# Output projection of the GNN layer computed untransposed in post0, with the transpose stage removed, and a reordered prologue and step schedule

A Trainium2 kernel in Tile, reviewed for correctness before it was run.

## The reference

~~~python
import numpy as np
import jax
import jax.numpy as jnp
def _softmax(x, axis=-1):
    return jax.nn.softmax(x, axis=axis)
def _gelu(x):
    return jax.nn.gelu(x, approximate=True)
def _silu(x):
    return jax.nn.silu(x)
def _sigmoid(x):
    return jax.nn.sigmoid(x)
def _layernorm(x, axis=-1, eps=1e-5):
    m = jnp.mean(x, axis=axis, keepdims=True)
    v = jnp.var(x, axis=axis, keepdims=True)
    return (x - m) / jnp.sqrt(v + eps)
def _scatter_add(tgt, idx, src, axis=0):
    return tgt.at[idx].add(src)
def _segment_sum(src, seg, n):
    return jax.ops.segment_sum(src, seg, n)
kernel_name = 'mk_adj_preln_d2_adj_64_eb52b3'
def setup_inputs(seed: int = 0):
    np.random.seed(seed)
    _w = jnp.asarray
    def _rec_inputs():
        import jax
        import jax.numpy as jnp
        _gk = jax.random.key(seed)
        x = -0.006082 + 1.001 * jax.random.normal(jax.random.fold_in(_gk, 1), (128, 128, 64), jnp.float32)
        _a = jax.random.bernoulli(jax.random.fold_in(_gk, 2), 0.0625, (128, 128, 128))
        _a = jnp.logical_or(_a, jnp.swapaxes(_a, -1, -2))
        _a = jnp.logical_or(_a, jnp.eye(128, dtype=bool))
        _af = _a.astype(jnp.float32)
        _af = _af * jax.random.uniform(jax.random.fold_in(_gk, 3), (128, 128, 128), jnp.float32, 0.05, 4.42607)
        adj = _af
        return x, adj
    x, adj = _rec_inputs()
    def _L0_gnn_setup():
        import jax, jax.numpy as jnp
        import numpy as np
        key = jax.random.key(seed)
        ks = jax.random.split(key, 6)
        B, N, F, H, O = (2, 512, 64, 192, 64)
        x = jax.random.normal(ks[0], (B, N, F), dtype=jnp.float32)
        adj = jax.random.normal(ks[1], (B, N, N), dtype=jnp.float32)
        W1 = jax.random.normal(ks[2], (2 * F, H), dtype=jnp.float32) * (1.0 / np.sqrt(2 * F))
        b1 = jax.random.normal(ks[3], (H,), dtype=jnp.float32) * 0.02
        W2 = jax.random.normal(ks[4], (H, O), dtype=jnp.float32) * (1.0 / np.sqrt(H))
        b2 = jax.random.normal(ks[5], (O,), dtype=jnp.float32) * 0.02
        return {'x': x, 'adj': adj, 'W1': W1, 'b1': b1, 'W2': W2, 'b2': b2}
    _L0_gnn_all = _L0_gnn_setup()
    _L0_gnn_in = {k: v for k, v in _L0_gnn_all.items() if k in ('W1', 'b1', 'W2', 'b2', )}
    del _L0_gnn_all
    def _L1_gnn_setup():
        import jax, jax.numpy as jnp
        import numpy as np
        B, N, F_IN, F_OUT = (32, 2048, 64, 64)
        key = jax.random.key(seed)
        k1, k2, k3 = jax.random.split(key, 3)
        vertices = jax.random.normal(k1, (B, N, F_IN), dtype=jnp.float32)
        g_mat = jax.random.uniform(k2, (B, N, N), dtype=jnp.float32)
        W = jax.random.normal(k3, (F_OUT, F_IN), dtype=jnp.float32) * (1.0 / np.sqrt(F_IN))
        return {'vertices': vertices, 'g_mat': g_mat, 'W': W}
    _L1_gnn_all = _L1_gnn_setup()
    _L1_gnn_in = {k: v for k, v in _L1_gnn_all.items() if k in ('W', )}
    del _L1_gnn_all
    return {
        "x": x,
        "adj": adj,
        "L0_gnn_W1": _L0_gnn_in["W1"],
        "L0_gnn_b1": _L0_gnn_in["b1"],
        "L0_gnn_W2": _L0_gnn_in["W2"],
        "L0_gnn_b2": _L0_gnn_in["b2"],
        "L1_gnn_W": _L1_gnn_in["W"],
    }
def reference(x, adj, L0_gnn_W1, L0_gnn_b1, L0_gnn_W2, L0_gnn_b2, L1_gnn_W):
    import jax
    import jax.numpy as jnp
    def _L0_gnn_ref(x, adj, W1, b1, W2, b2):
        import jax, jax.numpy as jnp
        import numpy as np
        F = x.shape[-1]
        mask = (adj > 0.0).astype(x.dtype)
        W1a, W1b = (W1[:F], W1[F:])
        xj_proj = x @ W1a
        diff = x[:, :, None, :] - x[:, None, :, :]
        h = jax.nn.relu(xj_proj[:, :, None, :] + diff @ W1b + b1)
        hm = jnp.einsum('bjkh,bjk->bjh', h, mask)
        deg = jnp.sum(mask, axis=-1)
        return hm @ W2 + deg[..., None] * b2
    def _L1_gnn_ref(vertices, g_mat, W):
        import jax, jax.numpy as jnp
        import numpy as np
        B, N, F_IN, F_OUT = (32, 2048, 64, 64)
        agg = jnp.einsum('bnm,bmf->bnf', g_mat, vertices)
        out = jnp.einsum('bnf,of->bno', agg, W)
        return out
    h = jnp.maximum(_layernorm(x, axis=-1), 0.0)
    x = x + _L0_gnn_ref(h, adj, L0_gnn_W1, L0_gnn_b1, L0_gnn_W2, L0_gnn_b2)
    h = jnp.maximum(_layernorm(x, axis=-1), 0.0)
    x = x + _L1_gnn_ref(h, adj, L1_gnn_W)
    return x
_drawn_inputs = setup_inputs
def setup_inputs(seed=0):
    import zlib
    import numpy as np
    out = dict(_drawn_inputs(seed))
    spreads = {}
    factors = {}
    for name, (base, spread) in spreads.items():
        noise = np.random.default_rng([zlib.crc32(name.encode()), seed]).standard_normal(out[name].shape)
        drawn = base * np.exp(spread * noise) if base else spread * noise
        out[name] = jnp.asarray(drawn.astype(out[name].dtype))
    for name, factor in factors.items():
        out[name] = (out[name] * factor).astype(out[name].dtype)
    return out
~~~

## The kernel before

This version passed the check below.

Parts that the change does not touch are left out, as marked.

~~~python
from contextlib import ExitStack
import concourse.bass as bass
import concourse.tile as tile
from concourse import mybir
from concourse.masks import make_identity
from concourse._compat import with_exitstack
F32 = mybir.dt.float32
BF16 = mybir.dt.bfloat16
I32 = mybir.dt.int32
AF = mybir.ActivationFunctionType
ALU = mybir.AluOpType
AX = mybir.AxisListType
PSUM = bass.MemoryType.PSUM
BIG = 128.0
def dense_path(tc, x, adj, W1, b1, W2, b2, W, out):
    nc = tc.nc
    B, N, F = x.shape
    H = W1.shape[1]
    O = W2.shape[1]
    P = 128
    HC = H // 2
    NJ = 4
    EPS = 1e-5
    with ExitStack() as ctx:
        const = ctx.enter_context(tc.tile_pool(name="dconst", bufs=1))
        work = ctx.enter_context(tc.tile_pool(name="dwork", bufs=2))
        ps = ctx.enter_context(tc.tile_pool(name="dps", bufs=2, space=PSUM))
        ident = const.tile([P, P], F32, tag="dident", name="dident")
        make_identity(nc, ident)
        eps = const.tile([P, 1], F32, tag="deps", name="deps")
        nc.gpsimd.memset(eps, EPS)
        wa = const.tile([F, H], F32, tag="dwa", name="dwa")
        wb = const.tile([F, H], F32, tag="dwb", name="dwb")
        w2 = const.tile([HC, 2, O], F32, tag="dw2", name="dw2")
        b1c = const.tile([HC, 2], F32, tag="db1", name="db1")
        b2s = const.tile([P, O], F32, tag="db2", name="db2")
        wl = const.tile([O, F], F32, tag="dwl", name="dwl")
        wlt = const.tile([F, O], F32, tag="dwlt", name="dwlt")
# ... lines 39 to 44 left out
        pw = ps.tile([F, O], F32, tag="dsm", name="dpw")
        nc.tensor.transpose(pw, wl, ident[0:O, 0:O])
        nc.vector.tensor_copy(wlt, pw)
        def norm(src, tag):
            sm = work.tile([P, 1], F32, tag="dsmm", name=f"dsm{tag}")
            nc.vector.tensor_reduce(sm, src, AX.X, ALU.add)
            mean = work.tile([P, 1], F32, tag="dmean", name=f"dmean{tag}")
            nc.vector.tensor_scalar(mean, sm, 1.0 / F, None, ALU.mult)
            xc = work.tile([P, F], F32, tag="dxc", name=f"dxc{tag}")
            nc.vector.tensor_scalar(xc, src, mean, None, ALU.subtract)
            sq = work.tile([P, F], F32, tag="dsq", name=f"dsq{tag}")
            nc.vector.tensor_tensor(sq, xc, xc, ALU.mult)
            vs = work.tile([P, 1], F32, tag="dvs", name=f"dvs{tag}")
            nc.vector.tensor_reduce(vs, sq, AX.X, ALU.add)
            sd = work.tile([P, 1], F32, tag="dsd", name=f"dsd{tag}")
            nc.scalar.activation(sd, vs, AF.Sqrt, bias=eps, scale=1.0 / F)
            rs = work.tile([P, 1], F32, tag="drs", name=f"drs{tag}")
            nc.vector.reciprocal(rs, sd)
            h = work.tile([P, F], F32, tag=f"dh{tag}", name=f"dh{tag}")
            nc.vector.tensor_scalar(h, xc, rs, 0.0, ALU.mult, ALU.max)
            return h
        with tc.For_i(0, B, 1) as b:
            xt = work.tile([P, F], F32, tag="dx", name="dx")
            nc.sync.dma_start(xt, x[bass.ds(b, 1)].rearrange("b n f -> n (b f)"))
            at = work.tile([P, N], F32, tag="dadj", name="dadj")
            nc.sync.dma_start(at, adj[bass.ds(b, 1)].rearrange("b j k -> j (b k)"))
            mask = work.tile([P, N], F32, tag="dmask", name="dmask")
            nc.vector.tensor_scalar(mask, at, 0.0, None, ALU.is_gt)
            h = norm(xt, "a")
            pt = ps.tile([P, P], F32, tag="dsm", name="dpt")
            nc.tensor.transpose(pt[0:F, :], h, ident)
            hT = work.tile([F, N], F32, tag="dhT", name="dhT")
            nc.vector.tensor_copy(hT, pt[0:F, :])
            pt2 = ps.tile([P, P], F32, tag="dsm", name="dpt2")
            nc.tensor.transpose(pt2, at, ident)
            aT = work.tile([P, N], F32, tag="daT", name="daT")
            nc.vector.tensor_copy(aT, pt2)
            mT = work.tile([P, N], F32, tag="dmT", name="dmT")
            nc.vector.tensor_scalar(mT, aT, 0.0, None, ALU.is_gt)
            Aq, Cq, hm = [], [], []
            for c in range(2):
                hs = slice(c * HC, (c + 1) * HC)
                pa = ps.tile([P, P], F32, tag="dsm", name=f"dpa{c}")
                nc.tensor.matmul(pa[0:HC, :], wa[:, hs], hT, start=True, stop=False)
                nc.tensor.matmul(pa[0:HC, :], wb[:, hs], hT, start=False, stop=True)
                a = work.tile([HC, N], F32, tag=f"dA{c}", name=f"dA{c}")
                nc.vector.tensor_scalar(a, pa[0:HC, :], b1c[:, c : c + 1], None, ALU.add)
                pc = ps.tile([P, P], F32, tag="dsm", name=f"dpc{c}")
                nc.tensor.matmul(pc[0:HC, :], wb[:, hs], hT, start=True, stop=True)
                cc = work.tile([HC, N], F32, tag=f"dC{c}", name=f"dC{c}")
# ... lines 95 to 97 left out
                hm.append(work.tile([HC, N], F32, tag=f"dhm{c}", name=f"dhm{c}"))
            for jb in range(N // NJ):
                mk = ps.tile([HC, NJ, N], F32, tag="dmk", name=f"dmk{jb}")
                for i in range(NJ):
                    j = jb * NJ + i
                    nc.tensor.matmul(
                        mk[:, i, :],
                        ident[:, j : j + 1].to_broadcast([P, HC]),
                        mask,
                        start=True,
                        stop=True,
                    )
                js = slice(jb * NJ, (jb + 1) * NJ)
                for c in range(2):
                    t = work.tile([HC, NJ, N], F32, tag="dt", name=f"dt{jb}_{c}")
# ... lines 113 to 121 left out
                    )
                    nc.vector.tensor_reduce(hm[c][:, js], t, AX.X, ALU.add)
            py = ps.tile([P, O], F32, tag="dy", name="dpy")
            for c in range(2):
                nc.tensor.matmul(py, hm[c], w2[:, c, :], start=c == 0, stop=False)
            nc.tensor.matmul(py, mT, b2s, start=False, stop=True)
            x1 = work.tile([P, F], F32, tag="dx1", name="dx1")
            nc.vector.tensor_tensor(x1, py, xt, ALU.add)
            h2 = norm(x1, "b")
            pg = ps.tile([P, P], F32, tag="dsm", name="dpg")
            nc.tensor.matmul(pg[0:F, :], h2, aT, start=True, stop=True)
            ag = work.tile([F, N], F32, tag="dag", name="dag")
            nc.vector.tensor_copy(ag, pg[0:F, :])
            po = ps.tile([P, O], F32, tag="dy", name="dpo")
            nc.tensor.matmul(po, ag, wlt, start=True, stop=True)
            ot = work.tile([P, O], F32, tag="dot", name="dot")
            nc.vector.tensor_tensor(ot, po, x1, ALU.add)
            nc.sync.dma_start(out[bass.ds(b, 1)].rearrange("b n o -> n (b o)"), ot)
@with_exitstack
# ... lines 141 to 151 left out
):
    nc = tc.nc
    def mm(*args, **kw):
        return tc.keep_in_program_order(nc.tensor.matmul(*args, **kw))
    def tp(*args, **kw):
        return tc.keep_in_program_order(nc.tensor.transpose(*args, **kw))
    class Engine:
# ... lines 159 to 161 left out
        def __getattr__(self, name):
# ... lines 163 to 166 left out
            return call
    vec, act, pool, sp = (Engine(e) for e in (nc.vector, nc.scalar, nc.gpsimd, nc.sync))
    B, N, F = x.shape
    H = W1.shape[1]
    O = W2.shape[1]
    P = 128
    G = 4
    NG = B // G
    D = 6
    E = 128
    Q = 4
    QN = N // Q
    JH = 64
    ND = D * JH
# ... lines 181 to 183 left out
    EPS = 1e-5
    assert N == P and F == 64 and O == F and C1 == 64 and B == NG * G
    flag = ctx.enter_context(tc.tile_pool(name="flag", bufs=1))
    ovf = flag.tile([P, G], F32, tag="ovf", name="ovf")
    vec.memset(ovf, 0.0)
    ovi = flag.tile([1, 1], I32, tag="ovi", name="ovi")
    with ExitStack() as main:
        const = main.enter_context(tc.tile_pool(name="const", bufs=1))
        loads = main.enter_context(tc.tile_pool(name="loads", bufs=2))
        grp = main.enter_context(tc.tile_pool(name="grp", bufs=2))
        one = main.enter_context(tc.tile_pool(name="one", bufs=1))
        tmp = main.enter_context(tc.tile_pool(name="tmp", bufs=2))
        ps_g = main.enter_context(tc.tile_pool(name="ps_g", bufs=3, space=PSUM))
        ps_m = main.enter_context(tc.tile_pool(name="ps_m", bufs=2, space=PSUM))
        def gtile(name):
            return ps_g.tile([P, 2, 512], F32, tag="g", name=name)
        def mtile(name):
            return ps_m.tile([P, 512], F32, tag="m", name=name)
        eps = const.tile([P, 1], F32, tag="eps", name="eps")
        pool.memset(eps, EPS)
        first = const.tile([P, 1], F32, tag="first", name="first")
        act.activation(first, eps, AF.Sqrt)
        w2bd = const.tile([P, 2, O], F32, tag="w2bd", name="w2bd")
        vec.memset(w2bd, 0.0)
        wl1 = const.tile([P, P], F32, tag="wl1", name="wl1")
        vec.memset(wl1, 0.0)
        ident = const.tile([P, P], F32, tag="ident", name="ident")
        make_identity(nc, ident)
        id64 = const.tile([P, 4], F32, tag="id64", name="id64")
        vec.tensor_tensor(id64, ident[:, 0:4], ident[:, F : F + 4], ALU.add)
        ones = const.tile([P, P], F32, tag="ones", name="ones")
        pool.memset(ones, 1.0)
        oneb = const.tile([P, P], BF16, tag="oneb", name="oneb")
        vec.memset(oneb, 1.0)
        upper = const.tile([P, P], F32, tag="upper", name="upper")
        pool.affine_select(
            upper, ones, pattern=[[1, P]], base=0, channel_multiplier=-1,
            compare_op=ALU.is_gt, fill=0.0,
        )
        trib = const.tile([P, P], BF16, tag="trib", name="trib")
        vec.scalar_tensor_tensor(trib, ident, BIG, upper, ALU.mult, ALU.add)
        triq = const.tile([P, P], BF16, tag="triq", name="triq")
        vec.memset(triq, 0.0)
        for q in range(Q):
            s = slice(q * QN, (q + 1) * QN)
            vec.tensor_copy(triq[s, s], trib[s, s])
        triq3 = tmp.tile([P, Q, 3, QN], BF16, tag="u0", name="triq3", bufs=1)
# ... lines 231 to 234 left out
        iov = const.tile([P, E], F32, tag="iov", name="iov")
        pool.iota(
            iov, pattern=[[1, E]], base=0, channel_multiplier=0,
            allow_small_or_imprecise_dtypes=True,
        )
        rks = const.tile([P, D, G * N], BF16, tag="rks", name="rks")
        for i in range(D):
            pool.memset(rks[:, i], float(i) + BIG)
        mident = const.tile([P, P], F32, tag="mident", name="mident")
        identb = const.tile([P, P], BF16, tag="identb", name="identb")
        id32 = const.tile([P, QN], F32, tag="id32", name="id32")
        id3 = const.tile([P, QN], BF16, tag="id3", name="id3")
        upb = const.tile([P, P], BF16, tag="upb", name="upb")
        ioe = const.tile([P, E], F32, tag="ioe", name="ioe")
        def constants():
            vec.tensor_scalar(mident, ident, -1.0, None, ALU.mult)
            vec.tensor_copy(identb, ident)
            vec.tensor_reduce(
                id32, ident.rearrange("p (q j) -> p j q", q=Q), AX.X, ALU.add
            )
            vec.tensor_copy(id3, id32)
            vec.tensor_copy(upb, upper)
            vec.tensor_scalar(ioe, iov, BIG, None, ALU.add)
        w1 = const.tile([P, 2, H], F32, tag="w1", name="w1")
        w2a = const.tile([C0, O], F32, tag="w2a", name="w2a")
        w2h = const.tile([C0, O], F32, tag="w2h", name="w2h")
        wl1t = const.tile([P, P], F32, tag="wl1t", name="wl1t")
        b2s = const.tile([P, O], F32, tag="b2s", name="b2s")
        b1c = const.tile([P, 1], F32, tag="b1c", name="b1c")
        bias = const.tile([P, H + O], F32, tag="bias", name="bias")
        wp = const.tile([P, 2 * H + O], F32, tag="wp", name="wp")
        wab = wp[:, H : 2 * H]
        biasp = const.tile([P, H + O], BF16, tag="biasp", name="biasp")
        def weight_loads():
            act.dma_start(w2a, W2[0:C0, :])
            act.dma_start(b1c, b1[0:C0].unsqueeze(1))
            act.dma_start(bias[:, 0:H], b1.unsqueeze(0).to_broadcast([P, H]))
            act.dma_start(b2s, b2.unsqueeze(0).to_broadcast([P, O]))
            for p in range(2):
                s = slice(p * F, (p + 1) * F)
                sp.dma_start(w1[s], W1.rearrange("(t f) h -> f t h", t=2))
        def weight_loads2():
            for p in range(2):
                s = slice(p * F, (p + 1) * F)
                sp.dma_start(w2bd[s, p, :], W2[C0:H, :])
                sp.dma_start(wl1[s, s], W)
        b1x = tmp.tile([P, P], F32, tag="qj", name="b1x", bufs=1)
        wT = one.tile([P, P], F32, tag="wT", name="wT")
        def weights_a():
            vec.tensor_scalar(w2h, w2a, 0.5, None, ALU.mult)
            vec.tensor_copy(b1x, b1c.to_broadcast([P, P]))
        def weights_b():
            pb = mtile("pb")
            mm(pb[:, 0:O], b1x, w2h, start=True, stop=True)
            vec.tensor_tensor(wab, w1[:, 0], w1[:, 1], ALU.add)
            pw = mtile("pw")
            tp(pw[:, 0:P], wab[:, 0:C0], ident)
            vec.tensor_tensor(bias[:, H : H + O], pb[:, 0:O], b2s, ALU.add)
            vec.tensor_scalar(wp[:, 0:H], w1[:, 1], -1.0, None, ALU.mult)
            vec.tensor_copy(wT, pw[:, 0:P])
            pc = mtile("pc")
            mm(pc[:, 0:O], wT, w2h, start=True, stop=True)
            return pc
        def weights_c(pc):
            left = bias
            for i in range(3):
                pt = one.tile([P, H + O], BF16, tag=f"bp{i}", name=f"bp{i}")
                vec.tensor_copy(pt, left)
                if i == 0:
                    vec.tensor_scalar(biasp, pt, id64[:, i : i + 1], None, ALU.mult)
                    vec.tensor_copy(wp[:, 2 * H : 2 * H + O], pc[:, 0:O])
                else:
                    vec.scalar_tensor_tensor(
                        biasp, pt, id64[:, i : i + 1], biasp, ALU.mult, ALU.add
                    )
                if i < 2:
                    nxt = one.tile([P, H + O], F32, tag=f"br{i}", name=f"br{i}")
                    vec.tensor_tensor(nxt, left, pt, ALU.subtract)
                    left = nxt
        def weights_d():
            pl = mtile("pl")
            tp(pl[:, 0:P], wl1, ident)
            vec.tensor_copy(wl1t, pl[:, 0:P])
        groups: dict[int, dict] = {}
        def bc(t, n, axis):
            shape = list(t.shape)
            shape.insert(axis, n)
            return t.unsqueeze(axis).to_broadcast(shape)
        def norm_a(src, u):
            st = tmp.tile([P, G, 6], F32, tag="st", name=f"st{u}")
            mv = tmp.tile([P, G, 2], F32, tag="mv", name=f"mv{u}")
# ... lines 326 to 330 left out
        def norm_b(src, mv, to, u):
            sd = tmp.tile([P, G], F32, tag="sd", name=f"sd{u}")
            sq = act.activation(sd, mv[:, :, 1], AF.Sqrt, bias=eps)
            if u == "a1":
                tc.keep_in_program_order(sq)
            rs = tmp.tile([P, G], F32, tag="rs", name=f"rs{u}")
            vec.reciprocal(rs, sd)
            mr = tmp.tile([P, G], F32, tag="mr", name=f"mr{u}")
            vec.scalar_tensor_tensor(mr, mv[:, :, 0], -1.0, rs, ALU.mult, ALU.mult)
            for b in range(G):
                act.activation(
                    to(b), src[:, b, :], AF.Relu, bias=mr[:, b : b + 1], scale=rs[:, b : b + 1]
                )
        def load(g):
            d = groups[g] = {}
            d["x"] = loads.tile([P, G, F], F32, tag="x", name=f"x{g}", bufs=3)
            sp.dma_start(d["x"], x[g * G : (g + 1) * G].rearrange("b n f -> n b f"))
            d["adj"] = loads.tile([P, G, N], F32, tag="adj", name=f"adj{g}")
            sp.dma_start(d["adj"], adj[g * G : (g + 1) * G].rearrange("b j k -> j b k"))
        def pre_adj(g):
            d = groups[g]
            pt = mtile(f"pt{g}")
            for b in range(G):
                tp(pt[:, b * N : (b + 1) * N], d["adj"][:, b, :], ident)
            d["adjT"] = grp.tile([P, G, N], F32, tag="adjT", name=f"adjT{g}", bufs=3)
            act.activation(
                d["adjT"].rearrange("k b j -> k (b j)"), pt, AF.Copy
            )
            d["maskT"] = grp.tile([P, G, N], BF16, tag="maskT", name=f"maskT{g}")
# ... lines 360 to 362 left out
        def pre_norm(g):
            d = groups[g]
            d["h"] = tmp.tile([P, 2, 2, F], F32, tag="h", name=f"h{g}", bufs=1)
            norm_b(d["x"], d["mv"], lambda b: d["h"][:, b % 2, b // 2, :], f"a{g}")
        def pre_rank(g):
            d = groups[g]
            pq = mtile(f"pq{g}")
            mm(
                pq, triq, d["maskT"].rearrange("k b j -> k (b j)"), start=True, stop=True
            )
            d["qs"] = grp.tile([P, G, N], BF16, tag="qs", name=f"qs{g}")
            qf = d["qs"].rearrange("k b j -> k (b j)")
            act.activation(qf, pq, AF.Copy)
            d["ov"] = grp.tile([P, G, N], BF16, tag="ov", name=f"ov{g}")
            vec.tensor_scalar(d["ov"], d["qs"], float(D) + BIG, None, ALU.is_ge)
        def pre_slots(g, first, last):
            d = groups[g]
            if first == 0:
                d["S"] = one.tile([P, D, G * N], BF16, tag="S", name=f"S{g}")
            n = last - first
            vec.tensor_tensor(
                d["S"][:, first:last], bc(d["qs"].rearrange("k b j -> k (b j)"), n, 1),
                rks[:, first:last], ALU.is_equal,
            )
            if last < D:
                return
            d["S3"] = grp.tile([K3, Q, D, G * N], BF16, tag="S3", name=f"S3{g}")
# ... lines 390 to 395 left out
        def first_ranks(g, qp):
            d = groups[g]
            pk = gtile(f"pk{g}_{qp}")
            if qp == 0:
                d["q3"] = tmp.tile([K3, Q, G * N], BF16, tag="T", name=f"q3{g}", bufs=3)
# ... lines 401 to 407 left out
        def first_slots(g, q):
            d = groups[g]
            if "S3" not in d:
                d["S3"] = grp.tile([K3, Q, D, G * N], BF16, tag="S3", name=f"S3{g}")
# ... lines 412 to 414 left out
        def pre_hT(g):
# ... lines 416 to 423 left out
            d["hT"] = tmp.tile([P, 2, N], F32, tag="hT", name=f"hT{g}", bufs=1)
# ... lines 425 to 427 left out
        def pre_count(g):
# ... lines 429 to 437 left out
            d["dn"] = grp.tile([P, 2, G], F32, tag="dn", name=f"dn{g}")
            vec.tensor_copy(d["dn"].rearrange("j t b -> j (t b)"), pd[:, 0 : 2 * G])
            d["ns"] = grp.tile([P, G], F32, tag="ns", name=f"ns{g}")
# ... lines 441 to 443 left out
            d["half"] = tmp.tile([P, G], F32, tag="half", name=f"half{g}")
# ... lines 445 to 447 left out
            d["nb"] = tmp.tile([P, G], BF16, tag="nb", name=f"nb{g}")
            vec.tensor_copy(d["nb"], pd[:, G : 2 * G])
        def pre_proj(g, r):
            d = groups[g]
            if r == 0:
                d["ca"] = grp.tile([P, 3, 2, G, H], BF16, tag="ca", name=f"ca{g}")
                d["z"] = grp.tile([P, G, H], F32, tag="z", name=f"z{g}")
                d["e"] = grp.tile([P, G, O], F32, tag="e", name=f"e{g}", bufs=3)
# ... lines 456 to 473 left out
            rest = tmp.tile([P, 2, 2, H], F32, tag="rest", name=f"rest{g}_{r}")
# ... lines 475 to 495 left out
            def add_x():
                pool.tensor_tensor(d["e"], d["e"], d["x"], ALU.add)
            if g == 0:
                vec.tensor_tensor(rest, x, parts[0], ALU.subtract)
# ... lines 500 to 503 left out
            second()
            third(pool)
            if r == 1:
                add_x()
        def pre_stack(g):
            d = groups[g]
            d["k3"] = grp.tile([K3, Q, 2, G, H], BF16, tag="k3", name=f"k3{g}")
            order = [(part, q) for part in range(3) for q in range(Q)]
# ... lines 512 to 518 left out
        def pre_edge_a(g):
            d = groups[g]
            pv = mtile(f"pv{g}")
            mm(pv[:, 0:G], upb, d["nb"], start=True, stop=True)
            mm(pv[:, G : 2 * G], oneb, d["nb"], start=True, stop=True)
            vec.tensor_tensor(ovf, ovf, pv[:, G : 2 * G], ALU.max)
            mid = tmp.tile([P, G], F32, tag="mid", name=f"mid{g}")
            vec.tensor_tensor(mid, d["half"], pv[:, 0:G], ALU.subtract)
            d["et"] = tmp.tile([P, G, E], F32, tag="et", name=f"et{g}", bufs=1)
            for b in range(G):
                act.activation(d["et"][:, b, :], iov, AF.Abs, bias=mid[:, b : b + 1])
        def pre_place(g):
            d = groups[g]
            pj = mtile(f"pj{g}")
            for b in range(G):
                mm(
                    pj[:, b * N : (b + 1) * N], d["ov"][:, b, :], trib,
                    start=b == 0, stop=False, skip_group_check=True,
                )
            mm(
                pj.rearrange("j (b k) -> j b k", b=G), upb, bc(d["nb"], N, 2),
                start=False, stop=True, skip_group_check=True,
            )
            d["qj"] = tmp.tile([P, G, N], BF16, tag="qj", name=f"qj{g}", bufs=1)
            act.activation(d["qj"].rearrange("j b k -> j (b k)"), pj, AF.Copy)
        def pre_edge_b(g):
            d = groups[g]
            for b in range(G):
                act.activation(
                    d["et"][:, b, :], d["et"][:, b, :], AF.Relu, bias=d["half"][:, b : b + 1]
                )
            d["R"] = grp.tile([P, G, E], BF16, tag="R", name=f"R{g}")
            act.activation(d["R"], d["et"], AF.Relu, bias=ones[:, 0:1], scale=-1.0)
        def pre_edge_c(g):
            d = groups[g]
            pr = mtile(f"prt{g}")
            for b in range(G):
                mm(
                    pr[:, b * N : (b + 1) * N], d["R"][:, b, :], identb, start=True, stop=True
                )
            d["RT"] = grp.tile([P, G, N], F32, tag="RT", name=f"RT{g}")
            act.activation(d["RT"].rearrange("e b j -> e (b j)"), pr, AF.Copy)
        def pre_edge_d(g):
            d = groups[g]
            pg = mtile(f"pgq{g}")
            for b in range(G):
                mm(
                    pg[:, b * E : (b + 1) * E], d["qj"][:, b, :], d["R"][:, b, :],
                    start=True, stop=True,
                )
            d["S2"] = grp.tile([P, G, E], BF16, tag="S2", name=f"S2{g}")
# ... lines 570 to 572 left out
        def edge_x(g, r):
            d = groups[g]
            if r == 0:
                d["X"] = grp.tile([P, G, H], F32, tag="X", name=f"X{g}", bufs=1)
            px = mtile(f"px{g}_{r}")
            for p in range(2):
                b = 2 * p + r
                for t, one_hot in enumerate(("S2", "R")):
                    for i in range(3):
                        mm(
                            px[:, p * H : (p + 1) * H], d[one_hot][:, b, :], d["ca"][:, i, t, b],
                            start=t + i == 0, stop=t + i == 3,
                        )
            pxv = px[:, 0 : 2 * H].rearrange("e (p u) -> e p u", p=2)
            act.activation(d["X"][:, r::2, 0:C0], pxv[:, :, 0:C0], AF.Abs)
            act.activation(d["X"][:, r::2, C0:H], pxv[:, :, C0:H], AF.Relu)
        def slot_sum(g):
            d = groups[g]
            d["hs"] = tmp.tile([P, G, N], F32, tag="hs", name=f"hs{g}", bufs=1)
            for p in range(2):
                bs = slice(2 * p, 2 * p + 2)
                pool.tensor_tensor(
                    d["hs"][:, bs], d["hm0"][:, 0, bs], d["hm0"][:, 1, bs], ALU.add
                )
        def edge_sum(g):
            d = groups[g]
            ph = mtile(f"pe0{g}")
            for b in range(G):
                o = ph[:, b * N : (b + 1) * N]
                mm(o, d["X"][:, b, 0:C0], d["RT"][:, b, :], start=True, stop=False)
                mm(o, d["z"][:, b, 0:C0], mident, start=False, stop=False)
                for i in range(3):
                    mm(
                        o, d["ca"][:, i, 0, b, 0:C0], d["maskT"][:, b, :],
                        start=False, stop=i == 2,
                    )
            d["u0"] = tmp.tile([P, G, N], F32, tag="u0", name=f"u0{g}", bufs=1)
            vec.tensor_tensor(
                d["u0"], ph.rearrange("h (b j) -> h b j", b=G), d["hs"], ALU.add
            )
        def edge_sum1(g):
            d = groups[g]
            ph = mtile(f"pe1{g}")
            for i, (l, m) in enumerate((("X", "RT"), ("z", None))):
                for b in (0, 2, 1, 3):
                    p, r = b // 2, b % 2
                    mm(
                        ph[p * C1 : (p + 1) * C1, r * N : (r + 1) * N], d[l][:, b, C0:H],
                        d[m][:, b, :] if m else mident, start=i + r == 0, stop=i == 1,
                        skip_group_check=True,
                    )
            d["u1"] = tmp.tile([P, 2, N], F32, tag="u1", name=f"u1{g}", bufs=1)
            vec.tensor_tensor(
                d["u1"], ph[:, 0 : 2 * N].rearrange("h (r j) -> h r j", r=2), d["hm1"], ALU.add
            )
        def post0(g):
            d = groups[g]
            py = mtile(f"py{g}")
            d["py"] = py
            for p in range(2):
                s = slice(p * O, (p + 1) * O)
                mm(
                    py[s, 0 : 2 * N], w2h,
                    d["u0"][:, 2 * p : 2 * p + 2].rearrange("h r j -> h (r j)"),
                    start=True, stop=False, skip_group_check=True,
                )
            w = w2bd.rearrange("h p o -> h (p o)")
            mm(
                py[:, 0 : 2 * N], w, d["u1"].rearrange("h r j -> h (r j)"),
                start=False, stop=True, skip_group_check=True,
            )
            d["ys"] = tmp.tile([P, 2, N], F32, tag="ys", name=f"ys{g}", bufs=1)
            act.activation(
                d["ys"].rearrange("p r j -> p (r j)"), py[:, 0 : 2 * N], AF.Copy
            )
        def post1(g):
            d = groups[g]
            pt = mtile(f"pty{g}")
            for r in range(2):
                tp(pt[:, r * N : (r + 1) * N], d["ys"][:, r], ident)
            d["x1"] = grp.tile([P, G, F], F32, tag="x1", name=f"x1{g}")
            vec.tensor_tensor(
                d["x1"].rearrange("j (p r) o -> j r p o", p=2),
                pt[:, 0 : 2 * N].rearrange("j (r p o) -> j r p o", r=2, p=2),
                d["e"].rearrange("j (p r) o -> j r p o", p=2),
                ALU.add,
            )
            d["mv"] = norm_a(d["x1"], f"b{g}")
        def post2(g):
            d = groups[g]
            d["h2"] = tmp.tile([P, G, F], F32, tag="h2", name=f"h2{g}", bufs=1)
            norm_b(d["x1"], d["mv"], lambda b: d["h2"][:, b, :], f"b{g}")
        def post3(g):
            d = groups[g]
            pg = mtile(f"pga{g}")
            for b in (0, 2, 1, 3):
                p, r = b // 2, b % 2
                mm(
                    pg[p * F : (p + 1) * F, r * N : (r + 1) * N], d["h2"][:, b], d["adjT"][:, b],
                    start=True, stop=True,
                )
            d["agg"] = tmp.tile([P, 2, N], F32, tag="agg", name=f"agg{g}", bufs=1)
            act.activation(
                d["agg"].rearrange("p r n -> p (r n)"), pg[:, 0 : 2 * N], AF.Copy
            )
        def post4(g):
            d = groups.pop(g)
            po = mtile(f"po{g}")
            por = po[:, 0 : G * O].rearrange("j (p r o) -> j r p o", p=2, r=2)
            for r in range(2):
                mm(por[:, r], d["agg"][:, r], wl1t, start=True, stop=True)
            ot = tmp.tile([P, G, O], F32, tag="ot", name=f"ot{g}", bufs=1)
            vec.tensor_tensor(
                ot, po[:, 0 : G * O].rearrange("j (b o) -> j b o", b=G), d["x1"], ALU.add
            )
            sp.dma_start(out[g * G : (g + 1) * G].rearrange("b n o -> n b o"), ot)
        class Job:
            def __init__(self, g, kind, b, jh, qp):
                self.g, self.kind, self.b, self.jh, self.qp = g, kind, b, jh, qp
                self.gt = gtile(f"g{g}_{kind}_{b}_{jh}_{qp}")
                if kind == 0:
                    self.parts = [(b, slice(0, C0), slice(0, P))]
                else:
                    self.parts = [
                        (2 * p + b, slice(C0, H), slice(p * C1, (p + 1) * C1)) for p in range(2)
                    ]
            def cols(self, rows, i):
                return self.gt[rows, i, 0:ND].rearrange("h (d j) -> h d j", d=D)
            def fill(self):
                d = groups[self.g]
                j0 = self.jh * JH
                for i in range(2):
                    q = 2 * self.qp + i
                    for b, us, rows in self.parts:
                        mm(
                            self.cols(rows, i), d["k3"][:, q, 0, b, us],
                            d["S3"][:, q, :, b * N + j0 : b * N + j0 + JH],
                            start=True, stop=False, skip_group_check=True,
                        )
                for w in range(2):
                    for i in range(2):
                        for b, us, rows in self.parts:
                            mm(
                                self.cols(rows, i)[:, :, w * QN : (w + 1) * QN],
                                d["k3"][:, 2 * self.jh + w, 1, b, us], bc(id3[0:K3, :], D, 1),
                                start=False, stop=w == 1, skip_group_check=True,
                            )
            def drain(self):
                g, b, jh, qp = self.g, self.b, self.jh, self.qp
                d = groups[g]
                js = slice(jh * JH, (jh + 1) * JH)
                if self.kind == 0:
                    if "hm0" not in d:
                        d["hm0"] = grp.tile([P, 2, G, N], F32, tag="hm0", name=f"hm0{g}")
                    vec.tensor_reduce(
                        d["hm0"][:, qp, b, js],
                        self.gt[:, :, 0:ND].rearrange("h i (d j) -> h j i d", d=D),
                        AX.XY, ALU.add, apply_absolute_value=True,
                    )
                    return
                key = f"T{b}_{jh}"
                if key not in d:
                    d[key] = tmp.tile([P, 2, 2 * D, JH], F32, tag="T", name=f"{key}_{g}", bufs=3)
                    d[key + "n"] = 0
                act.activation(
                    d[key][:, qp].rearrange("h (i d) j -> h i d j", i=2),
                    self.gt[:, :, 0:ND].rearrange("h i (d j) -> h i d j", d=D),
# ... lines 740 to 743 left out
                for n in (D, D // 2):
                    pool.tensor_tensor(t[:, qp, 0:n], t[:, qp, 0:n], t[:, qp, n : 2 * n], ALU.add)
                if d[key + "n"] == 2:
                    if "hm1" not in d:
                        d["hm1"] = grp.tile([P, 2, N], F32, tag="hm1", name=f"hm1{g}")
                    n = D // 2
                    pool.tensor_tensor(t[:, 0, 0:n], t[:, 0, 0:n], t[:, 1, 0:n], ALU.add)
                    pool.tensor_tensor(t[:, 0, 0], t[:, 0, 0], t[:, 0, 1], ALU.add)
                    pool.tensor_tensor(d["hm1"][:, b, js], t[:, 0, 0], t[:, 0, 2], ALU.add)
        AHEAD = {
            0: (pre_adj,),
            2: (pre_norm, pre_hT,),
            3: (pre_rank, lambda g: pre_slots(g, 0, 2),),
            4: (lambda g: pre_slots(g, 2, 4),),
            5: (pre_count,),
            6: (lambda g: pre_slots(g, 4, D),),
            7: (lambda g: pre_proj(g, 0),),
            9: (pre_edge_a,),
            12: (lambda g: pre_proj(g, 1), pre_stack,),
            19: (pre_edge_b,),
            20: (pre_place,),
            21: (pre_edge_c,),
            23: (pre_edge_d,),
        }
        OWN = {
            14: (lambda g: edge_x(g, 0),),
            15: (lambda g: edge_x(g, 1),),
        }
        BEHIND = {
            0: (slot_sum,),
            1: (edge_sum,),
            4: (edge_sum1,),
            8: (post0,),
            10: (post1,),
            15: (post2,),
            16: (post3,),
            19: (post4,),
        }
        ORDER = []
        for r in range(2):
            for jh in range(2):
                ORDER += [(0, b, jh, qp) for b in (r, 2 + r) for qp in range(2)]
                ORDER += [(1, r, jh, qp) for qp in range(2)]
        T = len(ORDER)
# ... lines 788 to 798 left out
        ORDERL = []
# ... lines 800 to 802 left out
        load(0)
        weight_loads()
        groups[0]["mv"] = norm_a(groups[0]["x"], "a0")
        weights_a()
        pre_adj(0)
        pre_norm(0)
        pc = weights_b()
        load(1)
        weight_loads2()
        pre_hT(0)
        first_ranks(0, 0)
        weights_c(pc)
        constants()
        pre_rank(0)
        pre_count(0)
        steps = [pre_proj(0, 0), pre_proj(0, 1)]
        for (zs, es, second, third, add_x), engine in zip(steps, (pool, vec)):
            if engine is vec:
                first_slots(0, 0)
            second()
            third(engine)
        pre_stack(0)
        first_ranks(0, 1)
        first_slots(0, 1)
        for zs, es, second, third, add_x in steps:
            zs()
            es()
        add_x()
        first_slots(0, 2)
        pre_adj(1)
        pre_norm(1)
        first_slots(0, 3)
        Engine.held = False
        early = {(f, 1) for f in (pre_adj, pre_norm)}
        FIRST = {
            2: pre_edge_a, 4: pre_place, 6: lambda g: weights_d(), 7: pre_edge_b, 9: pre_edge_d, 10: pre_edge_c
        }
        for g in range(NG):
# ... lines 841 to 854 left out
        om = one.tile([P, 1], F32, tag="om", name="om")
        vec.tensor_reduce(om, ovf, AX.X, ALU.max)
        vec.tensor_scalar(ovi, om[0:1, :], float(E), None, ALU.is_gt)
    over = nc.values_load(ovi[0:1, 0:1], min_val=0, max_val=1)
    with tc.If(over > 0):
        dense_path(tc, x, adj, W1, b1, W2, b2, W, out)
_INS = ["x", "adj", "L0_gnn_W1", "L0_gnn_b1", "L0_gnn_W2", "L0_gnn_b2", "L1_gnn_W"]
_OUTS = [((128, 128, 64), "float32")]
def kernel(**inputs):
# ... lines 864 to 867 left out
    from concourse.bass_utils import run_bass_kernel_spmd as _run
    nc = _bacc.Bacc("TRN2", target_bir_lowering=False, num_devices=1)
    arrays, args = {}, []
    for name in _INS:
        a = _np.ascontiguousarray(inputs[name])
        arrays[f"in_{name}_dram"] = a
        args.append(nc.dram_tensor(f"in_{name}_dram", a.shape, _mybir.dt.from_np(a.dtype), kind="ExternalInput").ap())
    for i, (shape, dtype) in enumerate(_OUTS):
        dt = _mybir.dt.from_np(_np.dtype(dtype))
        args.append(nc.dram_tensor(f"out_{i}_dram", shape, dt, kind="ExternalOutput").ap())
# ... lines 878 to 883 left out
~~~

## The change

The second-layer projection used to produce its result with features on partitions, copy it to SBUF and transpose it back through the tensor engine. The new post0 makes u0 and u1 the stationary operands and the weights the moving ones. The projection then lands with nodes on partitions and is added straight to e, which removes two transposes, one ScalarE copy, one PSUM tile and the post1 stage. Prologue work (the rks fills, constants, pre_rank, pre_count) and several per-step jobs are moved so that the engines wait less at start-up and between jobs.

~~~diff
--- before.py
+++ after.py
@@ -237,17 +237,17 @@
             iov, pattern=[[1, E]], base=0, channel_multiplier=0,
             allow_small_or_imprecise_dtypes=True,
         )
         rks = const.tile([P, D, G * N], BF16, tag="rks", name="rks")
-        for i in range(D):
-            pool.memset(rks[:, i], float(i) + BIG)
         mident = const.tile([P, P], F32, tag="mident", name="mident")
         identb = const.tile([P, P], BF16, tag="identb", name="identb")
         id32 = const.tile([P, QN], F32, tag="id32", name="id32")
         id3 = const.tile([P, QN], BF16, tag="id3", name="id3")
         upb = const.tile([P, P], BF16, tag="upb", name="upb")
         ioe = const.tile([P, E], F32, tag="ioe", name="ioe")
         def constants():
+            for i in range(D):
+                pool.memset(rks[:, i], float(i) + BIG)
             vec.tensor_scalar(mident, ident, -1.0, None, ALU.mult)
             vec.tensor_copy(identb, ident)
             vec.tensor_reduce(
                 id32, ident.rearrange("p (q j) -> p j q", q=Q), AX.X, ALU.add
@@ -627,36 +627,23 @@
             )
         def post0(g):
             d = groups[g]
             py = mtile(f"py{g}")
-            d["py"] = py
-            for p in range(2):
-                s = slice(p * O, (p + 1) * O)
-                mm(
-                    py[s, 0 : 2 * N], w2h,
-                    d["u0"][:, 2 * p : 2 * p + 2].rearrange("h r j -> h (r j)"),
+            for b in range(G):
+                mm(
+                    py[:, b * O : (b + 1) * O], d["u0"][:, b], w2h,
                     start=True, stop=False, skip_group_check=True,
                 )
+            pyr = py[:, 0 : G * O].rearrange("j (p r o) -> j r p o", p=2, r=2)
             w = w2bd.rearrange("h p o -> h (p o)")
-            mm(
-                py[:, 0 : 2 * N], w, d["u1"].rearrange("h r j -> h (r j)"),
-                start=False, stop=True, skip_group_check=True,
-            )
-            d["ys"] = tmp.tile([P, 2, N], F32, tag="ys", name=f"ys{g}", bufs=1)
-            act.activation(
-                d["ys"].rearrange("p r j -> p (r j)"), py[:, 0 : 2 * N], AF.Copy
-            )
-        def post1(g):
-            d = groups[g]
-            pt = mtile(f"pty{g}")
             for r in range(2):
-                tp(pt[:, r * N : (r + 1) * N], d["ys"][:, r], ident)
+                mm(
+                    pyr[:, r], d["u1"][:, r], w,
+                    start=False, stop=True, skip_group_check=True,
+                )
             d["x1"] = grp.tile([P, G, F], F32, tag="x1", name=f"x1{g}")
             vec.tensor_tensor(
-                d["x1"].rearrange("j (p r) o -> j r p o", p=2),
-                pt[:, 0 : 2 * N].rearrange("j (r p o) -> j r p o", r=2, p=2),
-                d["e"].rearrange("j (p r) o -> j r p o", p=2),
-                ALU.add,
+                d["x1"], py[:, 0 : G * O].rearrange("j (b o) -> j b o", b=G), d["e"], ALU.add
             )
             d["mv"] = norm_a(d["x1"], f"b{g}")
         def post2(g):
             d = groups[g]
@@ -752,13 +739,12 @@
                     pool.tensor_tensor(d["hm1"][:, b, js], t[:, 0, 0], t[:, 0, 2], ALU.add)
         AHEAD = {
             0: (pre_adj,),
             2: (pre_norm, pre_hT,),
-            3: (pre_rank, lambda g: pre_slots(g, 0, 2),),
-            4: (lambda g: pre_slots(g, 2, 4),),
+            3: (pre_rank, lambda g: pre_slots(g, 0, 2), lambda g: pre_slots(g, 2, 4),),
             5: (pre_count,),
-            6: (lambda g: pre_slots(g, 4, D),),
-            7: (lambda g: pre_proj(g, 0),),
+            6: (lambda g: pre_proj(g, 0),),
+            8: (lambda g: pre_slots(g, 4, D),),
             9: (pre_edge_a,),
             12: (lambda g: pre_proj(g, 1), pre_stack,),
             19: (pre_edge_b,),
             20: (pre_place,),
@@ -766,17 +752,16 @@
             23: (pre_edge_d,),
         }
         OWN = {
             14: (lambda g: edge_x(g, 0),),
-            15: (lambda g: edge_x(g, 1),),
+            17: (lambda g: edge_x(g, 1),),
         }
         BEHIND = {
             0: (slot_sum,),
             1: (edge_sum,),
             4: (edge_sum1,),
             8: (post0,),
-            10: (post1,),
-            15: (post2,),
+            14: (post2,),
             16: (post3,),
             19: (post4,),
         }
         ORDER = []
@@ -805,17 +790,15 @@
         groups[0]["mv"] = norm_a(groups[0]["x"], "a0")
         weights_a()
         pre_adj(0)
         pre_norm(0)
+        constants()
         pc = weights_b()
         load(1)
         weight_loads2()
         pre_hT(0)
         first_ranks(0, 0)
         weights_c(pc)
-        constants()
-        pre_rank(0)
-        pre_count(0)
         steps = [pre_proj(0, 0), pre_proj(0, 1)]
         for (zs, es, second, third, add_x), engine in zip(steps, (pool, vec)):
             if engine is vec:
                 first_slots(0, 0)
@@ -823,8 +806,10 @@
             third(engine)
         pre_stack(0)
         first_ranks(0, 1)
         first_slots(0, 1)
+        pre_rank(0)
+        pre_count(0)
         for zs, es, second, third, add_x in steps:
             zs()
             es()
         add_x()
~~~

## The check

The check is the build for the chip, then a run in the instruction-level simulator with its race detector on. The run must end, and the outputs must be finite and agree with the reference within bounds. The ways it can end:

A. it passes
B. a data race: two accesses to the same memory (SBUF, PSUM or DRAM) that nothing orders, a PSUM bank conflict among them
C. a semaphore race: a wait that different increments can meet, or an increment or clear that is not ordered with a wait and can change what the wait sees
D. deadlock or hang: instructions wait on each other for ever, whether the build finds the cycle, the simulator stops, or the run times out
E. NaN or inf turns up in an output or on the way
F. wrong values: finite, but they differ from the reference by more than the check allows
G. a read of memory that was never written or still holds another tile's data, or an access out of bounds
H. the build refuses the kernel: no space, an operand or instruction that the hardware rules do not allow, or a check of the builder such as low-precision accumulation
I. the chip stops the program with an error

## The review, before the run

**PSUM bits in post0 (least trust).** `py` is one `mtile`, `[P, 512]` F32, which is exactly one 2 KiB bank. The new loop issues four matmuls into it: `py[:, b * O : (b + 1) * O], d["u0"][:, b], w2h, start=True, stop=False`. Each output covers all 128 partitions and 64 columns.

The Trainium skill's page "PSUM — Partial Sum Buffer" says that a starting matmul clears the written-bits of the whole bank on every quadrant it writes. It leaves the data alone and sets bits only on its own columns. Tracing `py`:

- b=0: bits set on columns 0–63.
- b=1: everything cleared, then 64–127 set.
- b=2: everything cleared, then 128–191 set.
- b=3: everything cleared, then 192–255 set. Columns 0–191 hold data with clear bits.

Then `mm(pyr[:, r], d["u1"][:, r], w, start=False, ...)` runs.

- r=0 writes columns 0–63 and 128–191. The bits are clear, so it overwrites.
- r=1 writes 64–127 (clear, overwrites) and 192–255 (set, adds).

Graphs b=0, 1 and 2 of every group lose `u0 @ w2h`, and only b=3 is right. That is 96 of 128 graphs. The lost term carries 128 of the 192 hidden channels, summed over about 16 neighbours, so the error is large and flows through x1, the norm and the aggregation.

`tc.keep_in_program_order` fixes this order, so scheduling cannot rescue it. `skip_group_check=True` turns off the simulator's group check that might have objected.

The unchanged code shows that the simulator clears bank-wide. `pre_place` uses `start=b == 0`, and `edge_sum1` uses `start=i + r == 0`. Both rely on one start clearing columns that it does not write, and both passed. `edge_sum` may start once per b because each chain closes before the next begins. The old post0 had two starts, but on partitions 0–63 and 64–127, which are disjoint quadrants. `start=b == 0` would have been correct here.

**Could the dense path hide it?** It rewrites `out` only if an overflow count exceeds E=128. At about 12% density the expected count is roughly 85–90 per graph, so it should not run.

**Shapes and layout: safe.** The (p r o) index is (2p+r)·64+o = b·64+o. `u1` holds graph 2p+r at partitions p·64. `w2bd` is block diagonal, so `pyr[:, r]` receives the right pair. The split output against a flat 128-column moving operand already appears in post4. The add to `d["e"]` has matching `[P, 4, 64]` shapes and one PSUM input.

**Constants: safe.** `constants()` now runs before `weights_b`. Its inputs `ident`, `upper` and `iov` are written earlier. The `rks` fill precedes the visible reader, `pre_slots`.

**pre_rank(0) and pre_count(0) moved later.** They still precede `zs()` and `es()`. The tiles that `pre_proj` holds across this stretch must be gtiles: `rest` is `[P, 2, 2, H]`, 768 columns per partition, too wide for an mtile. Two gtiles plus the one for `first_ranks(0, 1)` fit in three slots. The mtile pair stays free for `pq` and `pd`, so no slot cycle appears. A hidden eager use of `ns` inside `pre_proj` is a small remaining doubt.

**Schedule: safe.** `S` has one slot, but its three writes stay in order at steps 3, 3 and 8, well before the next group. `X` has one slot; its last read is `edge_sum1` at step 4 and its next first write is at step 14. `mv` for the behind group lives from step 8 to 14, within two slots. post2 (14), post3 (16) and post4 (19) stay ordered.

**Races, semaphores, uninitialised reads.** Tile generates all waits, and the tensor add reads `py` after the last matmul. Every column read, 0–255, has been written. Nothing produces NaN, since eps still guards the norm.

**Build.** Left-out code could still name `post1` or `d["py"]`. This is unlikely, because the tail probably walks the BEHIND table.

Chances: A 3%, B 1%, C 0.5%, D 2%, E 0.5%, F 90%, G 1%, H 1.5%, I 0.5%.
Forecast: F.

## The result

The version gave wrong values.

~~~text
output 0 (128, 128, 64): relative error 5.269e-01 (under 2e-2 is asked for); farthest at (100, 71, 2): 46.97032165527344 for -59.53203582763672
~~~

## Why

**The fault.** It is in the new `post0`. All four graphs of a group share one tile, `py = mtile(f"py{g}")`. It is `[P, 512]` F32, one full 2 KiB PSUM bank. The first loop opens four accumulation groups in that bank before any is closed:

`py[:, b * O : (b + 1) * O], d["u0"][:, b], w2h,` with `start=True, stop=False, skip_group_check=True`.

A starting matmul clears the written-bits of the whole bank on every 32-partition quadrant it writes, not only those of its own columns. Each of these four writes all 128 partitions, so each clears the bits of the columns before it. The data stays in place.

- After b=0, columns 0–63 are marked.
- After b=1, only 64–127 are marked.
- After b=2, only 128–191 are marked.
- After b=3, only 192–255 are marked.

The second loop then adds the `u1` part into `pyr[:, r]` with `start=False`. By `"j (p r o) -> j r p o"`, r=0 covers graphs 0 and 2, and r=1 covers graphs 1 and 3. A matmul without start adds where the bit is set and overwrites where it is clear. Graphs 0, 1 and 2 therefore keep only `u1 @ w2bd` and lose `u0 @ w2h`. Graph 3 gets its sum. `mm` wraps each of these matmuls in `tc.keep_in_program_order`, so this order is fixed.

`x1` is then wrong for three graphs in four, and so are its norm, the aggregation and the output. The values stay finite, which gives a relative error of 5.269e-01 against 2e-2. The farthest element is in graph 100 = 25·4 + 0, which is b=0 of its group and so one of the graphs predicted to be wrong.

**Why the earlier version was right.** The old `post0` also had two starts, but on `py[s, 0 : 2 * N]` with s = partitions 0–63 and 64–127. Those are different quadrants, so neither start cleared the other's bits. Moving the graphs from partitions to columns of one bank removed that protection.

**Repair (not run).** In the `u0` loop write `start=b == 0`. The b=0 matmul then clears the bank. The matmuls for b=1, 2 and 3 find clear bits, overwrite their own disjoint columns and set the bits. Both `u1` matmuls then add everywhere. This cures the arithmetic rather than silencing a check. `pre_place` uses the same form (`start=b == 0, stop=False, skip_group_check=True`) and was in the version that passed.

**Lines that by reading play no part.** These are the moved `rks` fills, the earlier `constants()`, the later `pre_rank(0)` and `pre_count(0)`, the changed step numbers, and the plain add of `py` to `d["e"]`.

**Not settled.** No repaired version was run, and only the farthest element is given. Neither the correctness of the b=3 graphs nor the absence of a second, smaller error is shown. The size 0.527 was not derived.

## On a chip

Yes, the chip would give wrong numbers too, without any error. The Trainium skill's page "PSUM — Partial Sum Buffer" reports as measured on trn2 that a second start in the same bank and quadrant clears the first group's bits, so the first group's next matmul overwrites its partial sum. No chip run of this kernel is shown.

## The review in hindsight

The review was right in both cause and letter. The deciding step was writing down, start by start, which columns of `py` still had their bits set, and then laying `pyr[:, r]` over that list. It also showed that the simulator clears by bank, because `pre_place` and `edge_sum1` depend on one start clearing columns it does not write, and that code had passed. The farthest element, in graph 100, falls among the graphs it named.

One detail is loose. It says the lost term "carries 128 of the 192 hidden channels". The visible lines (`w2h` as half of `w2a`, the `AF.Abs` and `apply_absolute_value=True` paths, and `wp` and `bias` built from `w2h`) suggest that the own-node part of the linear half of those channels reaches the output through `e`. The neighbour part appears to be in `u0`, since `edge_sum` adds `d["ca"][:, i, 0, b, 0:C0]` against `d["maskT"]`, so it would be lost together with the absolute-value half. The forecast does not depend on this.

## What to carry to other kernels

When a change moves several accumulating results from separate partition quadrants into columns of one PSUM bank, recount the starts. While the groups are open together, only the first matmul issued in that bank and quadrant may carry start. Write out the marked columns after each matmul, then see where the later `start=False` matmuls add and where they overwrite. Look hardest where `skip_group_check=True` is set, since here the kernel built and ran and only the comparison with the reference showed the loss.
